# A change to a kernel

A Trainium2 kernel in raw Bass. Each change is traced through the code before it is run; then its result is given, and at the end why.

## The inputs

From the reference program:

~~~python
kernel_name = 'mk_dlrm_tower_d1_rec_r8_986b79'
~~~

The reference program's inputs, by name, type and shape:

~~~text
r_dense_features: float32 [512, 128]
ids: int32 [512, 26]
tbl_0: float32 [1000, 128]
tbl_1: float32 [12500, 128]
tbl_2: float32 [1000, 128]
tbl_3: float32 [1000, 128]
tbl_4: float32 [125000, 128]
tbl_5: float32 [1000, 128]
tbl_6: float32 [12500, 128]
tbl_7: float32 [1000, 128]
tbl_8: float32 [12500, 128]
tbl_9: float32 [12500, 128]
tbl_10: float32 [1250, 128]
tbl_11: float32 [1250, 128]
tbl_12: float32 [1250, 128]
tbl_13: float32 [1250, 128]
tbl_14: float32 [12500, 128]
tbl_15: float32 [1250, 128]
tbl_16: float32 [1250, 128]
tbl_17: float32 [1000, 128]
tbl_18: float32 [12500, 128]
tbl_19: float32 [1250, 128]
tbl_20: float32 [1000, 128]
tbl_21: float32 [1250, 128]
tbl_22: float32 [12500, 128]
tbl_23: float32 [1250, 128]
tbl_24: float32 [1000, 128]
tbl_25: float32 [1000, 128]
W_top1: float32 [607, 512]
b_top1: float32 [512]
W_top2: float32 [512, 256]
b_top2: float32 [256]
W_top3: float32 [256, 1]
~~~

## The kernel

This version passes the check below.

~~~python
from contextlib import ExitStack
import concourse.bass as bass
from concourse import mybir
F32 = mybir.dt.float32
I32 = mybir.dt.int32
U32 = mybir.dt.uint32
ALU = mybir.AluOpType
ACT = mybir.ActivationFunctionType
P = 128
Q = 32
QUADS = P // Q
SLOTS = 32
GROUP = 4
BANKS = 2
EARLY = 24
EARLY_CHUNKS = EARLY // QUADS
def pair_place(f, g):
    if g < EARLY:
        return Q * (g // EARLY_CHUNKS) + f, g % EARLY_CHUNKS
    return Q * (g - EARLY) + f, EARLY_CHUNKS
def dlrm_tower(nc, dense, ids, tables, w1_dense, w1_pairs, w2, vectors, out):
    B, D = dense.shape
    F = len(tables) + 1
    LATE = F - EARLY
    TILES = B // P
    N1, N2 = w1_dense.shape[2], w2.shape[2]
    C1, C2 = N1 // P, N2 // P
    CHUNKS = EARLY_CHUNKS + 1
    GROUPS = [range(k, min(k + GROUP, F)) for k in range(0, F, GROUP)]
    NG = len(GROUPS)
    EARLY_GROUPS = EARLY // GROUP
    PAR = 2
    STEPS = TILES // PAR
    assert C1 == 4 and C2 == 2 and D == P and TILES % PAR == 0 and LATE <= QUADS and PAR * NG % BANKS == 0
    ids_rows = ids.rearrange("(p t) f -> p t f", t=TILES)
    dense_rows = dense.rearrange("(p t) d -> p t d", t=TILES)
    with ExitStack() as ctx:
        def sb(name, shape, dt=F32):
            return ctx.enter_context(nc.sbuf_tensor(name, shape, dt))
        def ps(name, shape):
            return ctx.enter_context(nc.psum_tensor(name, shape, F32))
        def sem(name):
            return ctx.enter_context(nc.semaphore(name))
        ids_sb = sb("ids_sb", [P, PAR, F - 1], I32)
        rows = sb("rows", [P, PAR, F, D])
        cols = sb("cols", [P, PAR, P, SLOTS])
        pairs = sb("pairs", [P, PAR, CHUNKS, P])
        identity = sb("identity", [P, P])
        w1d = sb("w1d", [P, 2, N1])
        w1ds = sb("w1ds", [P, N1])
        w1p = sb("w1p", [P, CHUNKS, N1])
        w2s = sb("w2s", [P, C1, N2])
        vec = sb("vec", [P, C1 + C2 + C2])
        h1 = sb("h1", [P, C1, P])
        h2 = sb("h2", [P, C2, P])
        y = sb("y", [1, B])
        b1, b2, w3 = vec[:, 0:C1], vec[:, C1:C1 + C2], vec[:, C1 + C2:C1 + 2 * C2]
        y_tiles = y[:, :].rearrange("o (q k i r) -> o i r k q", k=QUADS, i=STEPS, r=PAR)
        turned = ps("turned", [P, BANKS, GROUP, P])
        gram_early = ps("gram_early", [P, Q, SLOTS])
        gram_late = ps("gram_late", [P, 512])
        gram_late_v = gram_late[:, 0:Q * QUADS * LATE].rearrange("p (q k g) -> p q k g", q=Q, k=QUADS)
        H2, Y = slice(2 * P, 3 * P), slice(3 * P, 4 * P)
        layer_ps = ps("layer_ps", [P, 2, 4 * P])
        y_ps = layer_ps[0:1, 1, Y]
        def h1_ps(n):
            c = n % (C1 // 2)
            return layer_ps[:, n // (C1 // 2), c * P:(c + 1) * P]
        ids_landed = [sem(f"ids_landed{r}") for r in range(PAR)]
        dense_landed = [sem(f"dense_landed{r}") for r in range(PAR)]
        gathered = [[sem(f"gathered{r}_{k}") for k in range(NG)] for r in range(PAR)]
        w1d_landed = sem("w1d_landed")
        w1p_landed = sem("w1p_landed")
        w2_landed = sem("w2_landed")
        vec_landed = sem("vec_landed")
        identity_zeroed = sem("identity_zeroed")
        identity_ready = sem("identity_ready")
        pads_zeroed = sem("pads_zeroed")
        w1d_summed = sem("w1d_summed")
        group_turned = [sem(f"group_turned{b}") for b in range(BANKS)]
        group_copied = [sem(f"group_copied{b}") for b in range(BANKS)]
        early_done = sem("early_done")
        late_done = [sem(f"late_done{r}") for r in range(PAR)]
        early_moved = {e: sem(f"early_moved_{e}") for e in ("act", "dve")}
        late_moved = {e: sem(f"late_moved_{e}") for e in ("act", "dve")}
        h1_done = [sem(f"h1_done{r}") for r in range(PAR)]
        h1_relued = {e: sem(f"h1_relued_{e}") for e in ("act", "dve")}
        h2_done = sem("h2_done")
        h2_relued = {e: sem(f"h2_relued_{e}") for e in ("act", "dve")}
        y_done = sem("y_done")
        y_copied = sem("y_copied")
        y_stored = sem("y_stored")
        def bank(r, k):
            return (r * NG + k) % BANKS
        def uses(i, r, k, b):
            return i * (PAR * NG // BANKS) + (r * NG + k + BANKS - 1 - b) // BANKS
        block = ctx.enter_context(nc.Block())
        @block.sync
        def _(sp):
            with sp.Fori(0, STEPS) as i:
                for r in range(PAR):
                    sp.wait_ge(late_done[r], i)
                    sp.dma_start(ids_sb[:, r, :], ids_rows[:, i * PAR + r, :]).then_inc(ids_landed[r], 16)
                    sp.dma_start(rows[:, r, 0, :], dense_rows[:, i * PAR + r, :]).then_inc(dense_landed[r], 16)
            sp.wait_ge(y_copied, TILES)
            sp.dma_start(out.rearrange("b o -> o b"), y[:]).then_inc(y_stored, 16)
            sp.wait_ge(y_stored, 16)
        @block.gpsimd
        def _(pool):
            pool.memset(identity[:], 0.0).then_inc(identity_zeroed, 1)
            pool.wait_ge(identity_zeroed, 1)
            pool.affine_select(out=identity[:], in_=identity[:], compare_op=ALU.not_equal, fill=1.0, base=0,
                               pattern=[[-1, P]], channel_multiplier=1).then_inc(identity_ready, 1)
            with pool.Fori(0, STEPS) as i:
                for r in range(PAR):
                    pool.wait_ge(late_done[r], i)
                    pool.wait_ge(ids_landed[r], (i + 1) * 16)
                    pool.nop(nofuse=True)
                    for k in range(NG):
                        for f in GROUPS[k]:
                            if f == 0:
                                continue
                            index = ids_sb[:, r, f - 1:f].bitcast(U32)
                            pool.indirect_dma_start(
                                rows[:, r, f, :], None, tables[f - 1],
                                bass.IndirectOffsetOnAxis(ap=index, axis=0)).then_inc(gathered[r][k], 16)
        @block.tensor
        def _(pe):
            def transposes(i, r, k):
                b = bank(r, k)
                if k == 0:
                    pe.wait_ge(dense_landed[r], (i + 1) * 16)
                n_gathers = len(GROUPS[k]) - (k == 0)
                pe.wait_ge(gathered[r][k], (i + 1) * (16 * n_gathers))
                pe.wait_ge(group_copied[b], uses(i, r, k, b))
                for n, f in enumerate(GROUPS[k]):
                    last = pe.transpose(turned[:, b, n, :], rows[:, r, f, :], identity[:])
                last.then_inc(group_turned[b], 1)
            def gram_of_early(i, r):
                for b in range(BANKS):
                    pe.wait_ge(group_copied[b], uses(i, r, EARLY_GROUPS, b))
                for e in early_moved:
                    pe.wait_ge(early_moved[e], i * PAR + r)
                for q in range(Q):
                    for quad in range(QUADS):
                        c = cols[:, r, QUADS * q + quad, 0:EARLY]
                        last = pe.matmul(gram_early[Q * quad:Q * quad + EARLY, q, 0:EARLY], c, c,
                                         start=True, stop=True)
                last.then_inc(early_done, 1)
            def gram_of_late(i, r):
                for b in range(BANKS):
                    pe.wait_ge(group_copied[b], uses(i, r, NG, b))
                for e in late_moved:
                    pe.wait_ge(late_moved[e], i * PAR + r)
                four = cols[:, r, :, :].rearrange("d (q k) f -> d q k f", k=QUADS)
                for q in range(Q):
                    last = pe.matmul(gram_late[:, q * QUADS * LATE:(q + 1) * QUADS * LATE],
                                     four[:, q, :, :].rearrange("d k f -> d (k f)"), four[:, q, :, EARLY:F],
                                     start=True, stop=True)
                last.then_inc(late_done[r], 1)
            def layer1(i, r, late):
                if not late:
                    for e in early_moved:
                        pe.wait_ge(early_moved[e], i * PAR + (r + 1))
                    pe.wait_ge(y_copied, i * PAR + r)
                    dense_cols = cols[:, r, :, 0].rearrange("d (q k) -> d k q", k=QUADS)
                    for n in range(C1):
                        pe.matmul(h1_ps(n), w1ds[:, n * P:(n + 1) * P], dense_cols,
                                  start=(n % (C1 // 2) == 0), stop=False, skip_group_check=True)
                    for c in range(EARLY_CHUNKS):
                        for n in range(C1):
                            pe.matmul(h1_ps(n), w1p[:, c, n * P:(n + 1) * P], pairs[:, r, c, :],
                                      start=False, stop=False, skip_group_check=True)
                else:
                    for e in late_moved:
                        pe.wait_ge(late_moved[e], i * PAR + (r + 1))
                    rows_used_here = Q * LATE
                    for n in range(C1):
                        last = pe.matmul(h1_ps(n), w1p[0:rows_used_here, EARLY_CHUNKS, n * P:(n + 1) * P],
                                         pairs[0:rows_used_here, r, EARLY_CHUNKS, :],
                                         start=False, stop=True, skip_group_check=True)
                    last.then_inc(h1_done[r], 1)
            def layer2(i, r):
                for e in h1_relued:
                    pe.wait_ge(h1_relued[e], i * PAR + (r + 1))
                for m in range(C2):
                    for n in range(C1):
                        last = pe.matmul(layer_ps[:, m, H2], w2s[:, n, m * P:(m + 1) * P], h1[:, n, :],
                                         start=(n == 0), stop=(n == C1 - 1))
                last.then_inc(h2_done, 1)
            def layer3(i, r):
                for e in h2_relued:
                    pe.wait_ge(h2_relued[e], i * PAR + (r + 1))
                for m in range(C2):
                    last = pe.matmul(y_ps, w3[:, m:m + 1], h2[:, m, :], start=(m == 0), stop=(m == C2 - 1))
                last.then_inc(y_done, 1)
            pe.wait_ge(identity_ready, 1)
            pe.wait_ge(pads_zeroed, 1)
            pe.wait_ge(w1d_summed, 1)
            pe.wait_ge(w1p_landed, 16)
            pe.wait_ge(w2_landed, 16)
            pe.wait_ge(vec_landed, 16)
            with pe.Fori(0, STEPS) as i:
                for r in range(PAR):
                    for k in range(EARLY_GROUPS):
                        transposes(i, r, k)
                    gram_of_early(i, r)
                    for k in range(EARLY_GROUPS, NG):
                        transposes(i, r, k)
                    gram_of_late(i, r)
                    layer1(i, r, late=False)
                    layer1(i, r, late=True)
                    layer2(i, r)
                    layer3(i, r)
        def copy_group(eng, copy, i, r, k):
            b = bank(r, k)
            eng.wait_ge(group_turned[b], uses(i, r, k, b) + 1)
            if k < BANKS:
                eng.wait_ge(late_done[r], i)
                eng.wait_ge(h1_done[r], i)
            n = len(GROUPS[k])
            f0 = GROUPS[k][0]
            copy(cols[:, r, :, f0:f0 + n].rearrange("d b f -> d f b"),
                 turned[:, b, 0:n, :]).then_inc(group_copied[b], 1)
        def move_early(eng, copy, i, r, quads, moved):
            eng.wait_ge(early_done, i * PAR + (r + 1))
            eng.wait_ge(h1_done[r], i)
            for quad in quads:
                for j in range(QUADS):
                    last = copy(pairs[Q * j:Q * j + EARLY, r, 0:EARLY_CHUNKS, Q * quad:Q * quad + Q],
                                gram_early[Q * quad:Q * quad + EARLY, :, EARLY_CHUNKS * j:EARLY_CHUNKS * (j + 1)]
                                .rearrange("f q c -> f c q"))
            last.then_inc(moved, 1)
        def move_late(eng, copy, i, r, quads, moved):
            eng.wait_ge(late_done[r], i + 1)
            for quad in quads:
                for j in range(LATE):
                    last = copy(pairs[Q * j:Q * j + Q, r, EARLY_CHUNKS, Q * quad:Q * quad + Q],
                                gram_late_v[Q * quad:Q * quad + Q, :, quad, j])
            last.then_inc(moved, 1)
        @block.scalar
        def _(act):
            act.dma_start(w1d[:], w1_dense).then_inc(w1d_landed, 16)
            act.dma_start(vec[:], vectors).then_inc(vec_landed, 16)
            act.dma_start(w1p[:], w1_pairs).then_inc(w1p_landed, 16)
            act.dma_start(w2s[:], w2).then_inc(w2_landed, 16)
            act.wait_ge(vec_landed, 16)
            act.wait_ge(pads_zeroed, 1)
            with act.Fori(0, STEPS) as i:
                for r in range(PAR):
                    for k in range(EARLY_GROUPS):
                        if bank(r, k) == 1:
                            copy_group(act, act.copy, i, r, k)
                    move_early(act, act.copy, i, r, (0, 1), early_moved["act"])
                    for k in range(EARLY_GROUPS, NG):
                        if bank(r, k) == 1:
                            copy_group(act, act.copy, i, r, k)
                    move_late(act, act.copy, i, r, (0, 1), late_moved["act"])
                    act.wait_ge(h1_done[r], i + 1)
                    act.wait_ge(h2_done, i * PAR + r)
                    for n in range(C1 // 2):
                        last = act.activation(h1[:, n, :], h1_ps(n), ACT.Relu, bias=b1[:, n:n + 1])
                    last.then_inc(h1_relued["act"], 1)
                    act.wait_ge(h2_done, i * PAR + (r + 1))
                    act.wait_ge(y_done, i * PAR + r)
                    act.activation(h2[:, 0, :], layer_ps[:, 0, H2], ACT.Relu,
                                   bias=b2[:, 0:1]).then_inc(h2_relued["act"], 1)
        @block.vector
        def _(dve):
            dve.memset(cols[:, :, :, F:SLOTS], 0.0)
            dve.memset(pairs[:], 0.0).then_inc(pads_zeroed, 1)
            dve.wait_ge(w1d_landed, 16)
            dve.tensor_tensor(w1ds[:], w1d[:, 0, :], w1d[:, 1, :], ALU.add).then_inc(w1d_summed, 1)
            dve.wait_ge(vec_landed, 16)
            dve.wait_ge(pads_zeroed, 1)
            with dve.Fori(0, STEPS) as i:
                for r in range(PAR):
                    for k in range(EARLY_GROUPS):
                        if bank(r, k) == 0:
                            copy_group(dve, dve.tensor_copy, i, r, k)
                    move_early(dve, dve.tensor_copy, i, r, (2, 3), early_moved["dve"])
                    for k in range(EARLY_GROUPS, NG):
                        if bank(r, k) == 0:
                            copy_group(dve, dve.tensor_copy, i, r, k)
                    move_late(dve, dve.tensor_copy, i, r, (2, 3), late_moved["dve"])
                    dve.wait_ge(h1_done[r], i + 1)
                    dve.wait_ge(h2_done, i * PAR + r)
                    for n in range(C1 // 2, C1):
                        last = dve.tensor_scalar(h1[:, n, :], h1_ps(n), b1[:, n:n + 1], 0.0, ALU.add, ALU.max)
                    last.then_inc(h1_relued["dve"], 1)
                    dve.wait_ge(h2_done, i * PAR + (r + 1))
                    dve.wait_ge(y_done, i * PAR + r)
                    dve.tensor_scalar(h2[:, 1, :], layer_ps[:, 1, H2], b2[:, 1:2], 0.0, ALU.add,
                                      ALU.max).then_inc(h2_relued["dve"], 1)
                    dve.wait_ge(y_done, i * PAR + (r + 1))
                    dve.tensor_copy(y_tiles[:, i, r, :, :],
                                    y_ps.rearrange("o (k q) -> o k q", k=QUADS)).then_inc(y_copied, 1)
def kernel(**inputs):
    import numpy as np
    import concourse.bacc as bacc
    from concourse.bass_utils import run_bass_kernel_spmd
    a = {k: np.ascontiguousarray(v) for k, v in inputs.items()}
    dense, ids = a["r_dense_features"], a["ids"]
    tables = [a[f"tbl_{n}"] for n in range(ids.shape[1])]
    w1, w2, w3 = a["W_top1"], a["W_top2"], a["W_top3"]
    D, F, N1 = dense.shape[1], len(tables) + 1, w1.shape[1]
    w1_dense = np.ascontiguousarray(np.stack([w1[:D], w1[-D:]], axis=1))
    w1_pairs = np.zeros((P, EARLY_CHUNKS + 1, N1), w1.dtype)
    row = D
    for f in range(F):
        for g in range(f + 1, F):
            w1_pairs[pair_place(f, g)] = w1[row]
            row += 1
    arrays = {
        "dense": dense, "ids": ids,
        **{f"table{n}": t for n, t in enumerate(tables)},
        "w1_dense": w1_dense, "w1_pairs": w1_pairs,
        "w2": np.ascontiguousarray(w2.reshape(N1 // P, P, -1).transpose(1, 0, 2)),
        "vectors": np.concatenate([v.reshape(-1, P).T for v in (a["b_top1"], a["b_top2"], w3)], axis=1),
    }
    nc = bacc.Bacc("TRN2", target_bir_lowering=False, num_devices=1)
    ap = {k: nc.dram_tensor(k, v.shape, mybir.dt.from_np(v.dtype), kind="ExternalInput").ap()
          for k, v in arrays.items()}
    out = nc.dram_tensor("out", (dense.shape[0], 1), F32, kind="ExternalOutput").ap()
    dlrm_tower(nc, ap["dense"], ap["ids"], [ap[f"table{n}"] for n in range(len(tables))],
               ap["w1_dense"], ap["w1_pairs"], ap["w2"], ap["vectors"], out)
    arrays = {k: np.ascontiguousarray(v) for k, v in arrays.items()}
    return run_bass_kernel_spmd(nc, [arrays], core_ids=[0]).results[0]["out"]
~~~

## The check

Each version is built for the chip and then run in the instruction-level simulator with its race detector on. The run must end, and the outputs must be finite and agree with the reference within bounds. A version can fail by a data race, a semaphore race, a deadlock, NaN or inf, wrong values, a read of memory that it has not written, or a refusal by the build. The simulator fills memory that was never written with NaN and refuses most reads of bytes that still belong to an earlier tile.

## Change 1, to the kernel above

~~~diff
--- before.py
+++ after.py
@@ -12,26 +12,30 @@
 SLOTS = 32
 GROUP = 4
 BANKS = 2
-EARLY = 24
-EARLY_CHUNKS = EARLY // QUADS
+PASSES = ((0, 16), (16, 28))
+def chunks(g0, g1):
+    return (g1 - g0) // QUADS
 def pair_place(f, g):
-    if g < EARLY:
-        return Q * (g // EARLY_CHUNKS) + f, g % EARLY_CHUNKS
-    return Q * (g - EARLY) + f, EARLY_CHUNKS
+    chunk0 = 0
+    for g0, g1 in PASSES:
+        if g < g1:
+            return SLOTS * ((g - g0) // chunks(g0, g1)) + f, chunk0 + (g - g0) % chunks(g0, g1)
+        chunk0 += chunks(g0, g1)
 def dlrm_tower(nc, dense, ids, tables, w1_dense, w1_pairs, w2, vectors, out):
     B, D = dense.shape
     F = len(tables) + 1
-    LATE = F - EARLY
     TILES = B // P
     N1, N2 = w1_dense.shape[2], w2.shape[2]
     C1, C2 = N1 // P, N2 // P
-    CHUNKS = EARLY_CHUNKS + 1
+    FIRST, SECOND = PASSES
+    CF, CS = chunks(*FIRST), chunks(*SECOND)
+    WIDE = QUADS * (FIRST[1] - FIRST[0])
     GROUPS = [range(k, min(k + GROUP, F)) for k in range(0, F, GROUP)]
     NG = len(GROUPS)
-    EARLY_GROUPS = EARLY // GROUP
+    FIRST_GROUPS = FIRST[1] // GROUP
     PAR = 2
     STEPS = TILES // PAR
-    assert C1 == 4 and C2 == 2 and D == P and TILES % PAR == 0 and LATE <= QUADS and PAR * NG % BANKS == 0
+    assert C1 == 4 and C2 == 2 and D == P and TILES % PAR == 0 and PAR * NG % BANKS == 0
     ids_rows = ids.rearrange("(p t) f -> p t f", t=TILES)
     dense_rows = dense.rearrange("(p t) d -> p t d", t=TILES)
     with ExitStack() as ctx:
@@ -44,11 +48,11 @@
         ids_sb = sb("ids_sb", [P, PAR, F - 1], I32)
         rows = sb("rows", [P, PAR, F, D])
         cols = sb("cols", [P, PAR, P, SLOTS])
-        pairs = sb("pairs", [P, PAR, CHUNKS, P])
+        pairs = sb("pairs", [P, PAR, CF + CS, P])
         identity = sb("identity", [P, P])
         w1d = sb("w1d", [P, 2, N1])
         w1ds = sb("w1ds", [P, N1])
-        w1p = sb("w1p", [P, CHUNKS, N1])
+        w1p = sb("w1p", [P, CF + CS, N1])
         w2s = sb("w2s", [P, C1, N2])
         vec = sb("vec", [P, C1 + C2 + C2])
         h1 = sb("h1", [P, C1, P])
@@ -57,15 +61,11 @@
         b1, b2, w3 = vec[:, 0:C1], vec[:, C1:C1 + C2], vec[:, C1 + C2:C1 + 2 * C2]
         y_tiles = y[:, :].rearrange("o (q k i r) -> o i r k q", k=QUADS, i=STEPS, r=PAR)
         turned = ps("turned", [P, BANKS, GROUP, P])
-        gram_early = ps("gram_early", [P, Q, SLOTS])
-        gram_late = ps("gram_late", [P, 512])
-        gram_late_v = gram_late[:, 0:Q * QUADS * LATE].rearrange("p (q k g) -> p q k g", q=Q, k=QUADS)
-        H2, Y = slice(2 * P, 3 * P), slice(3 * P, 4 * P)
+        gram = ps("gram", [P, Q, WIDE])
         layer_ps = ps("layer_ps", [P, 2, 4 * P])
-        y_ps = layer_ps[0:1, 1, Y]
-        def h1_ps(n):
-            c = n % (C1 // 2)
-            return layer_ps[:, n // (C1 // 2), c * P:(c + 1) * P]
+        h1_ps = [layer_ps[:, n // 2, n % 2 * P:(n % 2 + 1) * P] for n in range(C1)]
+        h2_ps = [layer_ps[:, m, 2 * P:3 * P] for m in range(C2)]
+        y_ps = layer_ps[0:1, 0, 3 * P:4 * P]
         ids_landed = [sem(f"ids_landed{r}") for r in range(PAR)]
         dense_landed = [sem(f"dense_landed{r}") for r in range(PAR)]
         gathered = [[sem(f"gathered{r}_{k}") for k in range(NG)] for r in range(PAR)]
@@ -75,34 +75,37 @@
         vec_landed = sem("vec_landed")
         identity_zeroed = sem("identity_zeroed")
         identity_ready = sem("identity_ready")
-        pads_zeroed = sem("pads_zeroed")
+        cols_zeroed = sem("cols_zeroed")
         w1d_summed = sem("w1d_summed")
+        rows_free = [sem(f"rows_free{r}") for r in range(PAR)]
         group_turned = [sem(f"group_turned{b}") for b in range(BANKS)]
         group_copied = [sem(f"group_copied{b}") for b in range(BANKS)]
-        early_done = sem("early_done")
-        late_done = [sem(f"late_done{r}") for r in range(PAR)]
-        early_moved = {e: sem(f"early_moved_{e}") for e in ("act", "dve")}
-        late_moved = {e: sem(f"late_moved_{e}") for e in ("act", "dve")}
-        h1_done = [sem(f"h1_done{r}") for r in range(PAR)]
-        h1_relued = {e: sem(f"h1_relued_{e}") for e in ("act", "dve")}
-        h2_done = sem("h2_done")
-        h2_relued = {e: sem(f"h2_relued_{e}") for e in ("act", "dve")}
+        first_done = sem("first_done")
+        first_moved = [sem(f"first_moved_{e}") for e in ("act", "dve")]
+        second_done = [sem(f"second_done_half{h}") for h in range(2)]
+        second_moved = [sem(f"second_moved_{e}") for e in ("act", "dve")]
+        layers_free = sem("layers_free")
+        h1_done = [sem(f"h1_done_{e}") for e in ("act", "dve")]
+        h1_relued = [sem(f"h1_relued_{e}") for e in ("act", "dve")]
+        h2_done = [sem(f"h2_done_{e}") for e in ("act", "dve")]
+        h2_relued = [sem(f"h2_relued_{e}") for e in ("act", "dve")]
         y_done = sem("y_done")
-        y_copied = sem("y_copied")
         y_stored = sem("y_stored")
         def bank(r, k):
             return (r * NG + k) % BANKS
         def uses(i, r, k, b):
             return i * (PAR * NG // BANKS) + (r * NG + k + BANKS - 1 - b) // BANKS
+        def tile_count(i, r):
+            return i * PAR + (r + 1)
         block = ctx.enter_context(nc.Block())
         @block.sync
         def _(sp):
             with sp.Fori(0, STEPS) as i:
                 for r in range(PAR):
-                    sp.wait_ge(late_done[r], i)
+                    sp.wait_ge(rows_free[r], i + 1)
                     sp.dma_start(ids_sb[:, r, :], ids_rows[:, i * PAR + r, :]).then_inc(ids_landed[r], 16)
                     sp.dma_start(rows[:, r, 0, :], dense_rows[:, i * PAR + r, :]).then_inc(dense_landed[r], 16)
-            sp.wait_ge(y_copied, TILES)
+            sp.wait_ge(layers_free, TILES + 1)
             sp.dma_start(out.rearrange("b o -> o b"), y[:]).then_inc(y_stored, 16)
             sp.wait_ge(y_stored, 16)
         @block.gpsimd
@@ -113,17 +116,16 @@
                                pattern=[[-1, P]], channel_multiplier=1).then_inc(identity_ready, 1)
             with pool.Fori(0, STEPS) as i:
                 for r in range(PAR):
-                    pool.wait_ge(late_done[r], i)
+                    pool.wait_ge(rows_free[r], i + 1)
                     pool.wait_ge(ids_landed[r], (i + 1) * 16)
                     pool.nop(nofuse=True)
                     for k in range(NG):
                         for f in GROUPS[k]:
-                            if f == 0:
-                                continue
-                            index = ids_sb[:, r, f - 1:f].bitcast(U32)
-                            pool.indirect_dma_start(
-                                rows[:, r, f, :], None, tables[f - 1],
-                                bass.IndirectOffsetOnAxis(ap=index, axis=0)).then_inc(gathered[r][k], 16)
+                            if f > 0:
+                                pool.indirect_dma_start(
+                                    rows[:, r, f, :], None, tables[f - 1], bass.IndirectOffsetOnAxis(
+                                        ap=ids_sb[:, r, f - 1:f].bitcast(U32), axis=0)
+                                ).then_inc(gathered[r][k], 16)
         @block.tensor
         def _(pe):
             def transposes(i, r, k):
@@ -132,169 +134,140 @@
                     pe.wait_ge(dense_landed[r], (i + 1) * 16)
                 n_gathers = len(GROUPS[k]) - (k == 0)
                 pe.wait_ge(gathered[r][k], (i + 1) * (16 * n_gathers))
-                pe.wait_ge(group_copied[b], uses(i, r, k, b))
+                if k >= BANKS:
+                    pe.wait_ge(group_copied[b], uses(i, r, k, b))
                 for n, f in enumerate(GROUPS[k]):
                     last = pe.transpose(turned[:, b, n, :], rows[:, r, f, :], identity[:])
                 last.then_inc(group_turned[b], 1)
-            def gram_of_early(i, r):
-                for b in range(BANKS):
-                    pe.wait_ge(group_copied[b], uses(i, r, EARLY_GROUPS, b))
-                for e in early_moved:
-                    pe.wait_ge(early_moved[e], i * PAR + r)
-                for q in range(Q):
-                    for quad in range(QUADS):
-                        c = cols[:, r, QUADS * q + quad, 0:EARLY]
-                        last = pe.matmul(gram_early[Q * quad:Q * quad + EARLY, q, 0:EARLY], c, c,
-                                         start=True, stop=True)
-                last.then_inc(early_done, 1)
-            def gram_of_late(i, r):
-                for b in range(BANKS):
-                    pe.wait_ge(group_copied[b], uses(i, r, NG, b))
-                for e in late_moved:
-                    pe.wait_ge(late_moved[e], i * PAR + r)
-                four = cols[:, r, :, :].rearrange("d (q k) f -> d q k f", k=QUADS)
-                for q in range(Q):
-                    last = pe.matmul(gram_late[:, q * QUADS * LATE:(q + 1) * QUADS * LATE],
-                                     four[:, q, :, :].rearrange("d k f -> d (k f)"), four[:, q, :, EARLY:F],
-                                     start=True, stop=True)
-                last.then_inc(late_done[r], 1)
-            def layer1(i, r, late):
-                if not late:
-                    for e in early_moved:
-                        pe.wait_ge(early_moved[e], i * PAR + (r + 1))
-                    pe.wait_ge(y_copied, i * PAR + r)
-                    dense_cols = cols[:, r, :, 0].rearrange("d (q k) -> d k q", k=QUADS)
+            def gram_of(r, q, g0, g1):
+                four = cols[:, r, QUADS * q:QUADS * (q + 1), :]
+                return pe.matmul(gram[:, q, 0:QUADS * (g1 - g0)], four.rearrange("d k f -> d (k f)"),
+                                 four[:, :, g0:g1], start=True, stop=True)
+            def layer1(r, n, weights, rhs, start, stop):
+                return pe.matmul(h1_ps[n], weights[:, n * P:(n + 1) * P], rhs,
+                                 start=start and n % 2 == 0, stop=stop, skip_group_check=True)
+            pe.wait_ge(identity_ready, 1)
+            with pe.Fori(0, STEPS) as i:
+                for r in range(PAR):
+                    for k in range(FIRST_GROUPS):
+                        transposes(i, r, k)
+                    for b in range(BANKS):
+                        pe.wait_ge(group_copied[b], uses(i, r, FIRST_GROUPS, b))
+                    for q in range(Q):
+                        last = gram_of(r, q, *FIRST)
+                    last.then_inc(first_done, 1)
+                    transposes(i, r, FIRST_GROUPS)
+                    pe.wait_ge(w1d_summed, 1)
+                    pe.wait_ge(w1p_landed, 16)
+                    pe.wait_ge(layers_free, tile_count(i, r))
                     for n in range(C1):
-                        pe.matmul(h1_ps(n), w1ds[:, n * P:(n + 1) * P], dense_cols,
-                                  start=(n % (C1 // 2) == 0), stop=False, skip_group_check=True)
-                    for c in range(EARLY_CHUNKS):
+                        layer1(r, n, w1ds, cols[:, r, :, 0].rearrange("d (q k) -> d k q", k=QUADS), True, False)
+                    for moved in first_moved:
+                        pe.wait_ge(moved, tile_count(i, r))
+                    for c in range(CF):
                         for n in range(C1):
-                            pe.matmul(h1_ps(n), w1p[:, c, n * P:(n + 1) * P], pairs[:, r, c, :],
-                                      start=False, stop=False, skip_group_check=True)
-                else:
-                    for e in late_moved:
-                        pe.wait_ge(late_moved[e], i * PAR + (r + 1))
-                    rows_used_here = Q * LATE
-                    for n in range(C1):
-                        last = pe.matmul(h1_ps(n), w1p[0:rows_used_here, EARLY_CHUNKS, n * P:(n + 1) * P],
-                                         pairs[0:rows_used_here, r, EARLY_CHUNKS, :],
-                                         start=False, stop=True, skip_group_check=True)
-                    last.then_inc(h1_done[r], 1)
-            def layer2(i, r):
-                for e in h1_relued:
-                    pe.wait_ge(h1_relued[e], i * PAR + (r + 1))
-                for m in range(C2):
-                    for n in range(C1):
-                        last = pe.matmul(layer_ps[:, m, H2], w2s[:, n, m * P:(m + 1) * P], h1[:, n, :],
-                                         start=(n == 0), stop=(n == C1 - 1))
-                last.then_inc(h2_done, 1)
-            def layer3(i, r):
-                for e in h2_relued:
-                    pe.wait_ge(h2_relued[e], i * PAR + (r + 1))
-                for m in range(C2):
-                    last = pe.matmul(y_ps, w3[:, m:m + 1], h2[:, m, :], start=(m == 0), stop=(m == C2 - 1))
-                last.then_inc(y_done, 1)
-            pe.wait_ge(identity_ready, 1)
-            pe.wait_ge(pads_zeroed, 1)
-            pe.wait_ge(w1d_summed, 1)
-            pe.wait_ge(w1p_landed, 16)
-            pe.wait_ge(w2_landed, 16)
-            pe.wait_ge(vec_landed, 16)
-            with pe.Fori(0, STEPS) as i:
-                for r in range(PAR):
-                    for k in range(EARLY_GROUPS):
+                            layer1(r, n, w1p[:, c, :], pairs[:, r, c, :], False, False)
+                    for k in range(FIRST_GROUPS + 1, NG):
                         transposes(i, r, k)
-                    gram_of_early(i, r)
-                    for k in range(EARLY_GROUPS, NG):
-                        transposes(i, r, k)
-                    gram_of_late(i, r)
-                    layer1(i, r, late=False)
-                    layer1(i, r, late=True)
-                    layer2(i, r)
-                    layer3(i, r)
+                    for b in range(BANKS):
+                        pe.wait_ge(group_copied[b], uses(i, r, NG, b))
+                    for half in range(2):
+                        for q in range(half * Q // 2, (half + 1) * Q // 2):
+                            last = gram_of(r, q, *SECOND)
+                            if q == 0:
+                                last.then_inc(rows_free[r], 1)
+                        last.then_inc(second_done[half], 1)
+                    for moved in second_moved:
+                        pe.wait_ge(moved, tile_count(i, r))
+                    for c in range(CF, CF + CS):
+                        for n in range(C1):
+                            last = layer1(r, n, w1p[:, c, :], pairs[:, r, c, :], False, c == CF + CS - 1)
+                            if c == CF + CS - 1 and n % 2 == 1:
+                                last.then_inc(h1_done[n // 2], 1)
+                    pe.wait_ge(w2_landed, 16)
+                    for m in range(C2):
+                        for n in range(C1):
+                            if m == 0 and n % 2 == 0:
+                                pe.wait_ge(h1_relued[n // 2], tile_count(i, r))
+                            last = pe.matmul(h2_ps[m], w2s[:, n, m * P:(m + 1) * P], h1[:, n, :],
+                                             start=(n == 0), stop=(n == C1 - 1))
+                        last.then_inc(h2_done[m], 1)
+                    pe.wait_ge(vec_landed, 16)
+                    for m in range(C2):
+                        pe.wait_ge(h2_relued[m], tile_count(i, r))
+                        last = pe.matmul(y_ps, w3[:, m:m + 1], h2[:, m, :], start=(m == 0), stop=(m == C2 - 1))
+                    last.then_inc(y_done, 1)
         def copy_group(eng, copy, i, r, k):
             b = bank(r, k)
             eng.wait_ge(group_turned[b], uses(i, r, k, b) + 1)
-            if k < BANKS:
-                eng.wait_ge(late_done[r], i)
-                eng.wait_ge(h1_done[r], i)
-            n = len(GROUPS[k])
-            f0 = GROUPS[k][0]
+            if k >= FIRST_GROUPS:
+                eng.wait_ge(first_done, tile_count(i, r))
+            f0, n = GROUPS[k][0], len(GROUPS[k])
             copy(cols[:, r, :, f0:f0 + n].rearrange("d b f -> d f b"),
                  turned[:, b, 0:n, :]).then_inc(group_copied[b], 1)
-        def move_early(eng, copy, i, r, quads, moved):
-            eng.wait_ge(early_done, i * PAR + (r + 1))
-            eng.wait_ge(h1_done[r], i)
+        def move(copy, r, quads, q0, q1, g0, g1, c0):
+            nc_ = chunks(g0, g1)
             for quad in quads:
                 for j in range(QUADS):
-                    last = copy(pairs[Q * j:Q * j + EARLY, r, 0:EARLY_CHUNKS, Q * quad:Q * quad + Q],
-                                gram_early[Q * quad:Q * quad + EARLY, :, EARLY_CHUNKS * j:EARLY_CHUNKS * (j + 1)]
-                                .rearrange("f q c -> f c q"))
-            last.then_inc(moved, 1)
-        def move_late(eng, copy, i, r, quads, moved):
-            eng.wait_ge(late_done[r], i + 1)
-            for quad in quads:
-                for j in range(LATE):
-                    last = copy(pairs[Q * j:Q * j + Q, r, EARLY_CHUNKS, Q * quad:Q * quad + Q],
-                                gram_late_v[Q * quad:Q * quad + Q, :, quad, j])
-            last.then_inc(moved, 1)
+                    g = quad * (g1 - g0) + nc_ * j
+                    last = copy(pairs[Q * j:Q * (j + 1), r, c0:c0 + nc_, Q * quad + q0:Q * quad + q1],
+                                gram[Q * quad:Q * (quad + 1), q0:q1, g:g + nc_].rearrange("f q c -> f c q"))
+            return last
+        def regroup(eng, copy, i, r, e):
+            quads = (2 * e, 2 * e + 1)
+            for k in range(FIRST_GROUPS):
+                if bank(r, k) == e:
+                    copy_group(eng, copy, i, r, k)
+            eng.wait_ge(first_done, tile_count(i, r))
+            move(copy, r, quads, 0, Q, *FIRST, 0).then_inc(first_moved[e], 1)
+            for k in range(FIRST_GROUPS, NG):
+                if bank(r, k) == e:
+                    copy_group(eng, copy, i, r, k)
+            for half in range(2):
+                eng.wait_ge(second_done[half], tile_count(i, r))
+                last = move(copy, r, quads, half * Q // 2, (half + 1) * Q // 2, *SECOND, CF)
+            last.then_inc(second_moved[e], 1)
         @block.scalar
         def _(act):
             act.dma_start(w1d[:], w1_dense).then_inc(w1d_landed, 16)
+            act.dma_start(w1p[:], w1_pairs).then_inc(w1p_landed, 16)
             act.dma_start(vec[:], vectors).then_inc(vec_landed, 16)
-            act.dma_start(w1p[:], w1_pairs).then_inc(w1p_landed, 16)
             act.dma_start(w2s[:], w2).then_inc(w2_landed, 16)
             act.wait_ge(vec_landed, 16)
-            act.wait_ge(pads_zeroed, 1)
+            act.wait_ge(cols_zeroed, PAR)
             with act.Fori(0, STEPS) as i:
                 for r in range(PAR):
-                    for k in range(EARLY_GROUPS):
-                        if bank(r, k) == 1:
-                            copy_group(act, act.copy, i, r, k)
-                    move_early(act, act.copy, i, r, (0, 1), early_moved["act"])
-                    for k in range(EARLY_GROUPS, NG):
-                        if bank(r, k) == 1:
-                            copy_group(act, act.copy, i, r, k)
-                    move_late(act, act.copy, i, r, (0, 1), late_moved["act"])
-                    act.wait_ge(h1_done[r], i + 1)
-                    act.wait_ge(h2_done, i * PAR + r)
-                    for n in range(C1 // 2):
-                        last = act.activation(h1[:, n, :], h1_ps(n), ACT.Relu, bias=b1[:, n:n + 1])
-                    last.then_inc(h1_relued["act"], 1)
-                    act.wait_ge(h2_done, i * PAR + (r + 1))
-                    act.wait_ge(y_done, i * PAR + r)
-                    act.activation(h2[:, 0, :], layer_ps[:, 0, H2], ACT.Relu,
-                                   bias=b2[:, 0:1]).then_inc(h2_relued["act"], 1)
+                    regroup(act, act.copy, i, r, 0)
+                    act.wait_ge(h1_done[0], tile_count(i, r))
+                    for n in range(2):
+                        last = act.activation(h1[:, n, :], h1_ps[n], ACT.Relu, bias=b1[:, n:n + 1])
+                    last.then_inc(h1_relued[0], 1)
+                    act.wait_ge(h2_done[0], tile_count(i, r))
+                    act.activation(h2[:, 0, :], h2_ps[0], ACT.Relu, bias=b2[:, 0:1]).then_inc(h2_relued[0], 1)
         @block.vector
         def _(dve):
-            dve.memset(cols[:, :, :, F:SLOTS], 0.0)
-            dve.memset(pairs[:], 0.0).then_inc(pads_zeroed, 1)
+            dve.memset(y[:], 0.0).then_inc(layers_free, 1)
+            for r in range(PAR):
+                dve.memset(ids_sb[:, r, :], 0).then_inc(rows_free[r], 1)
+            for r in range(PAR):
+                dve.memset(cols[:, r], 0.0).then_inc(cols_zeroed, 1)
             dve.wait_ge(w1d_landed, 16)
             dve.tensor_tensor(w1ds[:], w1d[:, 0, :], w1d[:, 1, :], ALU.add).then_inc(w1d_summed, 1)
             dve.wait_ge(vec_landed, 16)
-            dve.wait_ge(pads_zeroed, 1)
+            dve.wait_ge(cols_zeroed, PAR)
             with dve.Fori(0, STEPS) as i:
                 for r in range(PAR):
-                    for k in range(EARLY_GROUPS):
-                        if bank(r, k) == 0:
-                            copy_group(dve, dve.tensor_copy, i, r, k)
-                    move_early(dve, dve.tensor_copy, i, r, (2, 3), early_moved["dve"])
-                    for k in range(EARLY_GROUPS, NG):
-                        if bank(r, k) == 0:
-                            copy_group(dve, dve.tensor_copy, i, r, k)
-                    move_late(dve, dve.tensor_copy, i, r, (2, 3), late_moved["dve"])
-                    dve.wait_ge(h1_done[r], i + 1)
-                    dve.wait_ge(h2_done, i * PAR + r)
-                    for n in range(C1 // 2, C1):
-                        last = dve.tensor_scalar(h1[:, n, :], h1_ps(n), b1[:, n:n + 1], 0.0, ALU.add, ALU.max)
-                    last.then_inc(h1_relued["dve"], 1)
-                    dve.wait_ge(h2_done, i * PAR + (r + 1))
-                    dve.wait_ge(y_done, i * PAR + r)
-                    dve.tensor_scalar(h2[:, 1, :], layer_ps[:, 1, H2], b2[:, 1:2], 0.0, ALU.add,
-                                      ALU.max).then_inc(h2_relued["dve"], 1)
-                    dve.wait_ge(y_done, i * PAR + (r + 1))
+                    regroup(dve, dve.tensor_copy, i, r, 1)
+                    dve.wait_ge(h1_done[1], tile_count(i, r))
+                    for n in range(2, C1):
+                        last = dve.tensor_scalar(h1[:, n, :], h1_ps[n], b1[:, n:n + 1], 0.0, ALU.add, ALU.max)
+                    last.then_inc(h1_relued[1], 1)
+                    dve.wait_ge(h2_done[1], tile_count(i, r))
+                    dve.tensor_scalar(h2[:, 1, :], h2_ps[1], b2[:, 1:2], 0.0, ALU.add,
+                                      ALU.max).then_inc(h2_relued[1], 1)
+                    dve.wait_ge(y_done, tile_count(i, r))
                     dve.tensor_copy(y_tiles[:, i, r, :, :],
-                                    y_ps.rearrange("o (k q) -> o k q", k=QUADS)).then_inc(y_copied, 1)
+                                    y_ps.rearrange("o (k q) -> o k q", k=QUADS)).then_inc(layers_free, 1)
 def kernel(**inputs):
     import numpy as np
     import concourse.bacc as bacc
@@ -305,7 +278,7 @@
     w1, w2, w3 = a["W_top1"], a["W_top2"], a["W_top3"]
     D, F, N1 = dense.shape[1], len(tables) + 1, w1.shape[1]
     w1_dense = np.ascontiguousarray(np.stack([w1[:D], w1[-D:]], axis=1))
-    w1_pairs = np.zeros((P, EARLY_CHUNKS + 1, N1), w1.dtype)
+    w1_pairs = np.zeros((P, sum(chunks(*p) for p in PASSES), N1), w1.dtype)
     row = D
     for f in range(F):
         for g in range(f + 1, F):
~~~

### Trace

**1. The hunks, in order.**
- Constants and `pair_place`: `EARLY` gives way to `PASSES = ((0, 16), (16, 28))`, which changes the layout of `w1_pairs`.
- Shapes: `CF` = 4, `CS` = 3, `WIDE` = 64, `FIRST_GROUPS` = 4. `pairs` and `w1p` have 7 chunks.
- PSUM: one `gram` [128, 32, 64]. `y_ps` moves from bank 1 to bank 0 of `layer_ps`.
- Semaphores: `pads_zeroed` becomes `cols_zeroed`. `rows_free` and `layers_free` are new, each seeded by a DVE memset. `h1_done` and `h2_done` are split by engine, and `late_done` becomes `second_done`, split by half.
- SP and Pool wait on `rows_free[r] >= i + 1`.
- PE: groups 0 and 1 of each tile lose their `group_copied` wait. Both passes use one matmul per q. Layer 1 starts before the last transposes.
- Copies and moves: the waits on `h1_done`/`late_done` and on earlier `h2_done`/`y_done` go. ACT takes bank 0, DVE bank 1.
- DVE start-up: memsets of `y`, `ids_sb`, and all of `cols`. The memset of `pairs` is gone.
- Host: the chunk count of `w1_pairs`.

**2. Space and shapes.** F is 27, 26 tables plus dense; the old assertion bounds it by 28. `turned` is 2·4·128·4 = 4096 B, `gram` 32·64·4 = 8192 B, `layer_ps` 4096 B: 16384 B, exactly the 16 KiB of PSUM. The former total was 14336 B. Eight q of 256 B fill one bank, so no matmul output of 64 or 48 columns crosses a bank. `pairs` had 6 + 1 chunks and now has 4 + 3. Everything fits.

**3. Is each pair's value in the row where its weight is?** `gram_of` puts sample k, slot f at partition 32k + f, and sample k', slot g at column k'·(g1−g0) + g − g0. `move` reads partitions `Q*quad:Q*(quad+1)` and columns from `quad * (g1 - g0) + nc_ * j`, which is the k = k' block. For g = 22: second pass, j = 6//3 = 2, chunk 4 + 6%3 = 4. `pair_place` gives row 64 + f, chunk 4. For g = 26: j = 3, chunk 5, matching. For g = 15: row 96 + f, chunk 3, matching. Column `Q*quad + q` holds sample 4q + quad, as do `dense_cols`' "d k q" order and `y_tiles`. Closed.

**4. With `pairs` never zeroed, is some byte unwritten?** j = 0..3 covers all 128 partitions, the quads of both engines cover all 128 columns, and chunks 0–3 and 4–6 are written, the latter in q halves 0–15 and 16–31. Every byte read by layer 1 is written. The matmul sources include slots 16–31 before the first tile fills them: `dve.memset(cols[:, r], 0.0)` wrote them. ACT and DVE wait for `cols_zeroed >= 2` before any copy, and PE waits for `group_copied` from both. On later visits those slots hold finite older columns, whose rows (f ≥ 16 with g < 16) meet zero weights. Slot 27 stays zero. Closed.

**5. Transposes without a wait.** Tile 0: group 0 uses bank 0, group 1 bank 1, both unused. Tile 1 (r = 1): group 0 uses bank (7+0)%2 = 1, group 1 bank 0. Before tile 0's second gram, PE waited for `uses(0, 0, 7, b)`: b = 0 gives 8//2 = 4, b = 1 gives 7//2 = 3, all seven copies. So both banks were evacuated. For tile 2 the preceding wait is `uses(0,1,7,b)` = 7 and 7. The last tile is the same with larger i.

**6. `cols` reuse.** Group 0 at (i+1, r) overwrites slots that PE read at (i, r). The copy waits for `group_turned`, whose increment sits on a transpose issued after those matmuls. The Trainium skill's TensorE page says MATMULs complete in program order, so the reads have ended. Within a tile, groups 4–6 write slots 16–26, while the first gram reads all 32 slots: `eng.wait_ge(first_done, tile_count(i, r))` holds them. Layer 1 meanwhile reads only slot 0 of each sample, disjoint bytes from those copies.

**7. `gram` reuse and banks.** The second gram overwrites what the first pass's move reads. PE waited for both `first_moved` semaphores before the pair chunks, ahead of it in program order. The next tile's first gram follows both `second_moved` waits. While engines move half 0 (q 0–15, 4096 B, banks 0–1 of `gram`), PE writes half 1 (banks 2–3). ACT reads quadrants 0 and 1 and DVE quadrants 2 and 3, so their simultaneous reads in one bank do not collide under the Trainium skill's PSUM rule of bank × quadrant.

**8. `layer_ps`.** Bank 0 holds h1 0 and 1, h2 0 and y; bank 1 holds h1 2 and 3 and h2 1. `h1_done[0]` fires at n = 1 of the final chunk; PE's remaining matmuls n = 2, 3 go to bank 1 while ACT reads bank 0... but does the final chunk return to bank 0? No: c = 6 is last and n ascends. Layer 2's m = 0 waits for `h1_relued[0]` before writing bank 0, and has waited for `h1_relued[1]` at n = 2 before m = 1 writes bank 1. ACT reads h2 0 while m = 1 writes bank 1. `y_ps` in bank 0 is written after `h2_relued[0]`, while DVE may still read bank 1. The next tile's layer 1 waits for `layers_free >= t + 1`: the memset plus t copies of y. No overlap is left.

**9. Written bits.** n = 0 starts bank 0 and clears its bits; n = 1 overwrites where bits are clear; n = 2 and 3 repeat this in bank 1. Transposes inserted between layer-1 chunks touch only `turned`. Layer 2 and layer 3 start only after the bank's h1 or h2 sums were finished and read.

**10. Removed waits on `h1`, `h2`, `pairs`.** ACT writes `h1` of tile t+1 after `h1_done[0]` of t+1, which PE issues after layer 2 of t. `h2` follows `h2_done` of t+1, after layer 3 of t. `pairs[r]` follows `first_done` or `second_done` of the new tile, after the old tile's layer 1. Ordered by PE completion.

**11. `rows_free`: can the PE's increment stand in for DVE's?** PE's first increment needs the gathers, which Pool issues after `rows_free[r] >= 1`, and `dense_landed`, which SP issues after the same wait. DVE's must therefore be first. The increment on q = 0 of the second gram follows all transposes, which waited for every gather, so both `rows` and `ids_sb` are free. `layers_free` is incremented only by DVE; SP's `TILES + 1` is all of them. `y`'s memset precedes its copies through PE's wait and `y_done`.

**12. Deadlock.** r = 0: PE turns 0–3, ACT copies 0, 2 and DVE 1, 3; first gram; PE turns 4 (bank 0, its two copies done), then needs `first_moved`, which each engine gives before copying any of groups 4–6. Groups 5 and 6 follow, 6 needing the copy of 4, which ACT does next. r = 1 swaps banks: 4 and 6 go to DVE. DVE copies y of tile t−1 before its regroup of t, so `layers_free` arrives. Start-up waits: ACT issues its DMAs before waiting for DVE's memsets, and DVE then waits for `w1d_landed`. No cycle.

**13. Legality.** The three-dimensional moving operand with flat output has the form `gram_of_late` had. Moves are fp32, start at multiples of 32 and use one PSUM input. Memsets are in SBUF.

**14. Weighing.** No fault was met. The riskiest access is the unwaited overwrite of `cols` and `turned` by a new tile; it closes with the `group_copied` waits before the second gram and `group_turned` on in-order PE work. A residual doubt is how the detector treats order through PE completion and mixed increments of `rows_free`. The forecast is a pass.

Verdict before the run: it passes the check (chance of passing: 87 in 100).

### Result

The version passed the check.

## Why change 1 passed

A near version failed with a data race:

~~~text
PsumBankConflict: PSUM bank conflict (core 0): PE WRITE(layer_ps) and the earlier DVE READ(layer_ps) both use PSUM bank 7, partitions 0-31, and nothing orders them: the earlier instruction is DVE instruction #35 and engine PE is only synchronized with DVE instructions through #33.
[cut]
~~~

From that version to this one:

~~~diff
--- before.py
+++ after.py
@@ -66,5 +66,5 @@
         h1_ps = [layer_ps[:, n // 2, n % 2 * P:(n % 2 + 1) * P] for n in range(C1)]
         h2_ps = [layer_ps[:, m, 2 * P:3 * P] for m in range(C2)]
-        y_ps = layer_ps[0:1, 1, 3 * P:4 * P]
+        y_ps = layer_ps[0:1, 0, 3 * P:4 * P]
         ids_landed = [sem(f"ids_landed{r}") for r in range(PAR)]
         dense_landed = [sem(f"dense_landed{r}") for r in range(PAR)]
@@ -186,12 +186,11 @@
                                 last.then_inc(h1_done[n // 2], 1)
                     pe.wait_ge(w2_landed, 16)
-                    for e in range(2):
-                        pe.wait_ge(h1_relued[e], tile_count(i, r))
-                        for m in range(C2):
-                            for n in range(2 * e, 2 * e + 2):
-                                last = pe.matmul(h2_ps[m], w2s[:, n, m * P:(m + 1) * P], h1[:, n, :],
-                                                 start=(n == 0), stop=(n == C1 - 1))
-                            if e == 1:
-                                last.then_inc(h2_done[m], 1)
+                    for m in range(C2):
+                        for n in range(C1):
+                            if m == 0 and n % 2 == 0:
+                                pe.wait_ge(h1_relued[n // 2], tile_count(i, r))
+                            last = pe.matmul(h2_ps[m], w2s[:, n, m * P:(m + 1) * P], h1[:, n, :],
+                                             start=(n == 0), stop=(n == C1 - 1))
+                        last.then_inc(h2_done[m], 1)
                     pe.wait_ge(vec_landed, 16)
                     for m in range(C2):
~~~

The version could most easily have broken in `layer_ps`, where the deciding rule, from the message and the Trainium skill's PSUM page, is that PE may not write a bank × quadrant that another engine may still be reading. Bank 7 is `layer_ps[:, 1]`, which holds h1 parts 2 and 3 and `h2_ps[1]`.

The near version waited only for `h1_relued[0]`, ACT's, and then ran `for m in range(C2)`. That wrote `h2_ps[1]` in bank 7 while DVE could still be reading `h1_ps[2]` or `h1_ps[3]` there. Counting DVE's compute instructions from 1, without waits, gives 6 at start-up, 2 copies, 8 moves, 1 copy and 16 moves: the last move is #33 (`second_moved`) and the n = 3 relu is #35. So this is likely the reported pair.

Here m = 0 finishes all four n first. At n = 2, `pe.wait_ge(h1_relued[n // 2], tile_count(i, r))` orders DVE's reads before m = 1 touches bank 7.

The other hunk removes a second overlap: `y_ps` in bank 7 would be written after `h2_relued[0]` alone, while DVE may read `h2_ps[1]`. With `y_ps` in bank 0 of `layer_ps`, that same wait covers ACT's read there. That second overlap is inferred from the code; no run reports it separately.

On a chip. No chip run of this version is shown, and a pass in the simulator leaves that open.

The trace in hindsight. The forecast was right. Step 8 decided it: it placed h1, h2 and y by bank, found the n = 2 wait on `h1_relued[1]` ahead of m = 1, and saw that y in bank 0 leaves DVE's read of bank 1 alone. Step 2 took F = 27, 26 tables plus dense. Step 14 called the reuse of `cols` and `turned` the riskiest access; the near run shows that the shared `layer_ps` banks were at least as easy to break. The pass settles step 14's doubt about the detector: it accepts the order through PE completion and the mixed increments of `rows_free`.

To carry over. When one semaphore per engine replaces a joint wait before matmuls, list for each PSUM bank the matmul writes which engine last reads it, and check that this engine's semaphore is awaited before the first write to that bank, even at different columns.
